# A change to a kernel

A Trainium2 kernel in Tile. Each change is traced through the code before it is run; then its result is given, and at the end why.

## The reference

~~~python
import numpy as np
import jax
import jax.numpy as jnp
def _softmax(x, axis=-1):
    return jax.nn.softmax(x, axis=axis)
def _gelu(x):
    return jax.nn.gelu(x, approximate=True)
def _silu(x):
    return jax.nn.silu(x)
def _sigmoid(x):
    return jax.nn.sigmoid(x)
def _layernorm(x, axis=-1, eps=1e-05):
    m = jnp.mean(x, axis=axis, keepdims=True)
    v = jnp.var(x, axis=axis, keepdims=True)
    return (x - m) / jnp.sqrt(v + eps)
def _scatter_add(tgt, idx, src, axis=0):
    return tgt.at[idx].add(src)
def _segment_sum(src, seg, n):
    return jax.ops.segment_sum(src, seg, n)
kernel_name = 'mk_xattn_ffn_d1_seqx_r8_828e6c'
def setup_inputs(seed: int=0):
    np.random.seed(seed)
    _w = jnp.asarray
    def _rec_inputs():
        import jax
        import jax.numpy as jnp
        _rk = jax.random.key(seed)
        x = 7.22e-05 + 1 * jax.random.normal(jax.random.fold_in(_rk, 1), (64, 128, 128), jnp.float32)
        _lenS = 128 - jax.random.randint(jax.random.fold_in(_rk, 7), (64,), 0, max(1, 128 // 4) + 1, jnp.int32)
        _lenS2 = 77 - jax.random.randint(jax.random.fold_in(_rk, 8), (64,), 0, max(1, 77 // 4) + 1, jnp.int32)
        _ctx_768P = jax.random.normal(jax.random.fold_in(_rk, 11), (64, 16, 96), jnp.float32)
        _ctx_768c = jax.random.dirichlet(jax.random.fold_in(_rk, 511), 0.3 * jnp.ones((16,), jnp.float32), (64, 77))
        _ctx_768t = jnp.einsum('bsk,bkd->bsd', _ctx_768c, _ctx_768P)
        _ctx_768t = _ctx_768t * jax.lax.rsqrt(jnp.mean(jnp.square(_ctx_768t)) + 1e-12) * 0.953939
        ctx_768 = 2.09791e-05 + 1.00001 * (_ctx_768t + 0.3 * jax.random.normal(jax.random.fold_in(_rk, 611), (64, 77, 96), jnp.float32))
        return (x, ctx_768)
    x, ctx_768 = _rec_inputs()
    def _L0_xattn_setup():
        import jax, jax.numpy as jnp
        import numpy as np
        NUM_HEADS = 16
        key = jax.random.key(seed)
        ks = jax.random.split(key, 8)
        dim, cond_dim = (128, 96)
        B, N, condN = (4, 256, 128)
        s = lambda k, shp, fan: jax.random.normal(k, shp, dtype=jnp.float32) * fan ** (-0.5)
        return {'x': jax.random.normal(ks[0], (B, N, dim), dtype=jnp.float32), 'cond': jax.random.normal(ks[1], (B, condN, cond_dim), dtype=jnp.float32), 'q_w': s(ks[2], (dim, dim), dim), 'q_b': jnp.zeros((dim,), jnp.float32), 'kv_w': s(ks[3], (cond_dim, 2 * dim), cond_dim), 'kv_b': jnp.zeros((2 * dim,), jnp.float32), 'proj_w': s(ks[4], (dim, dim), dim), 'proj_b': jnp.zeros((dim,), jnp.float32)}
    _L0_xattn_all = _L0_xattn_setup()
    _L0_xattn_in = {k: v for k, v in _L0_xattn_all.items() if k in ('q_w', 'q_b', 'kv_w', 'kv_b', 'proj_w', 'proj_b')}
    del _L0_xattn_all
    def _L0_ffn_setup():
        import jax, jax.numpy as jnp
        import numpy as np
        E = 8
        K = 2
        D = 128
        H = 4 * D
        EPS = 1e-05
        TEMP = 1.5
        key = jax.random.key(seed)
        ks = jax.random.split(key, 6)
        B, T = (2, 256)
        x = jax.random.normal(ks[0], (B, T, D), dtype=jnp.float32)
        gamma = jnp.ones((D,), dtype=jnp.float32)
        beta = jnp.zeros((D,), dtype=jnp.float32)
        router_w = jax.random.normal(ks[1], (E, D), dtype=jnp.float32) * 0.02
        W1 = jax.random.normal(ks[2], (E, D, H), dtype=jnp.float32) * 0.02
        W2 = jax.random.normal(ks[3], (E, H, D), dtype=jnp.float32) * 0.02
        return {'x': x, 'gamma': gamma, 'beta': beta, 'router_w': router_w, 'W1': W1, 'W2': W2}
    _L0_ffn_all = _L0_ffn_setup()
    _L0_ffn_in = {k: v for k, v in _L0_ffn_all.items() if k in ('gamma', 'beta', 'router_w', 'W1', 'W2')}
    del _L0_ffn_all
    return {'x': x, 'ctx_768': ctx_768, 'L0_xattn_q_w': _L0_xattn_in['q_w'], 'L0_xattn_q_b': _L0_xattn_in['q_b'], 'L0_xattn_kv_w': _L0_xattn_in['kv_w'], 'L0_xattn_kv_b': _L0_xattn_in['kv_b'], 'L0_xattn_proj_w': _L0_xattn_in['proj_w'], 'L0_xattn_proj_b': _L0_xattn_in['proj_b'], 'L0_ffn_gamma': _L0_ffn_in['gamma'], 'L0_ffn_beta': _L0_ffn_in['beta'], 'L0_ffn_router_w': _L0_ffn_in['router_w'], 'L0_ffn_W1': _L0_ffn_in['W1'], 'L0_ffn_W2': _L0_ffn_in['W2']}
def reference(x, ctx_768, L0_xattn_q_w, L0_xattn_q_b, L0_xattn_kv_w, L0_xattn_kv_b, L0_xattn_proj_w, L0_xattn_proj_b, L0_ffn_gamma, L0_ffn_beta, L0_ffn_router_w, L0_ffn_W1, L0_ffn_W2):
    import jax
    import jax.numpy as jnp
    def _L0_xattn_ref(x, cond, q_w, q_b, kv_w, kv_b, proj_w, proj_b):
        import jax, jax.numpy as jnp
        import numpy as np
        NUM_HEADS = 16
        B, N, C = x.shape
        condN = cond.shape[1]
        H = NUM_HEADS
        hd = C // H
        scale = hd ** (-0.5)
        q = (x @ q_w + q_b).reshape(B, N, H, hd).transpose(0, 2, 1, 3)
        kv = (cond @ kv_w + kv_b).reshape(B, condN, 2, H, hd)
        k = kv[:, :, 0].transpose(0, 2, 1, 3)
        v = kv[:, :, 1].transpose(0, 2, 1, 3)
        attn = jnp.einsum('bhnd,bhmd->bhnm', q * scale, k)
        attn = jax.nn.softmax(attn, axis=-1)
        out = jnp.einsum('bhnm,bhmd->bhnd', attn, v)
        out = out.transpose(0, 2, 1, 3).reshape(B, N, C)
        return out @ proj_w + proj_b
    def _L0_ffn_ref(x, gamma, beta, router_w, W1, W2):
        import jax, jax.numpy as jnp
        import numpy as np
        E = 8
        K = 2
        D = 128
        H = 4 * D
        EPS = 1e-05
        TEMP = 1.5
        res = x
        mu = jnp.mean(x, axis=-1, keepdims=True)
        var = jnp.mean(jnp.square(x - mu), axis=-1, keepdims=True)
        xn = (x - mu) * jax.lax.rsqrt(var + EPS) * gamma + beta
        logits = jnp.einsum('btd,ed->bte', xn, router_w)
        probs = jax.nn.softmax(logits / TEMP, axis=-1)
        w, idx = jax.lax.top_k(probs, K)
        wdense = jnp.sum(jax.nn.one_hot(idx, E, dtype=w.dtype) * w[..., None], axis=-2)
        h = jax.nn.silu(jnp.einsum('btd,edf->betf', xn, W1))
        y = jnp.einsum('betf,efd->betd', h, W2)
        out = jnp.einsum('bte,betd->btd', wdense, y)
        return out + res
    x = x + _L0_xattn_ref(_layernorm(x, axis=-1), ctx_768, L0_xattn_q_w, L0_xattn_q_b, L0_xattn_kv_w, L0_xattn_kv_b, L0_xattn_proj_w, L0_xattn_proj_b)
    x = x + _L0_ffn_ref(_layernorm(x, axis=-1), L0_ffn_gamma, L0_ffn_beta, L0_ffn_router_w, L0_ffn_W1, L0_ffn_W2)
    return x
_drawn_inputs = setup_inputs
def setup_inputs(seed=0):
    import zlib
    import numpy as np
    out = dict(_drawn_inputs(seed))
    spreads = {'L0_xattn_q_b': (0.0, 0.347),
     'L0_xattn_kv_b': (0.0, 0.1),
     'L0_xattn_proj_b': (0.0, 0.1),
     'L0_ffn_gamma': (1.0, 0.6),
     'L0_ffn_beta': (0.0, 0.8)}
    factors = {'L0_ffn_router_w': 8.0, 'L0_ffn_W1': 8.0, 'L0_ffn_W2': 8.0}
    for name, (base, spread) in spreads.items():
        noise = np.random.default_rng([zlib.crc32(name.encode()), seed]).standard_normal(out[name].shape)
        drawn = base * np.exp(spread * noise) if base else spread * noise
        out[name] = jnp.asarray(drawn.astype(out[name].dtype))
    for name, factor in factors.items():
        out[name] = (out[name] * factor).astype(out[name].dtype)
    return out
~~~

## The kernel

This version passes the check below. Parts that the changes do not touch are left out, as marked.

~~~python
from contextlib import ExitStack
import concourse.bass as bass
import concourse.tile as tile
from concourse import bass_utils, mybir
from concourse._compat import with_exitstack
from concourse.masks import make_identity, make_upper_triangular
F32 = mybir.dt.float32
F16 = mybir.dt.float16
I32 = mybir.dt.int32
AF = mybir.ActivationFunctionType
ALU = mybir.AluOpType
AX = mybir.AxisListType
PSUM = bass.MemoryType.PSUM
P = 128
NB = 64
NK = 77
NH = 16
HD = 8
CD = 96
NE = 8
HF = 512
G = 4
# ... lines 23 to 33 stand in the diff
def merge(*streams):
    order = [(t, n, f) for n, s in enumerate(streams) for t, f in s]
    order.sort(key=lambda o: (o[0], o[1]))
    for _, _, f in order:
        f()
def over(lo, hi, steps):
    n = len(steps)
    return [(lo + (hi - lo) * (i + 0.5) / n, f) for i, f in enumerate(steps)]
@with_exitstack
def kernel_body(ctx, tc, x, cond, q_w, q_b, kv_w, kv_b, proj_w, proj_b, gamma, beta, router_w, W1, W2, out):
    nc = tc.nc
    scale = float(HD) ** -0.5
    cp = ctx.enter_context(tc.tile_pool(name="const", bufs=1))
    p1 = ctx.enter_context(tc.tile_pool(name="p1", bufs=1))
    p2 = ctx.enter_context(tc.tile_pool(name="p2", bufs=2))
    p3 = ctx.enter_context(tc.tile_pool(name="p3", bufs=3))
    pools = {}
    for tag, n in [(t, n) for t, n in PS.items() if n]:
        pools[tag] = ctx.enter_context(tc.tile_pool(name=f"ps_{tag}", bufs=n, space=PSUM))
    def psum(use, shape, dt, name):
        tag = USE[use]
        return pools[tag].tile(shape, dt, tag=tag, name=name)
    xbt = x.rearrange("b p d -> p b d")
    cbt = cond.rearrange("b p d -> p b d")
    obt = out.rearrange("b p d -> p b d")
    ident = cp.tile([P, P], F32, name="ident")
    make_identity(nc, ident)
    ident16 = cp.tile([P, P], F16, name="ident16")
    nc.vector.tensor_copy(ident16, ident)
    tri = cp.tile([P, P], F16, name="tri")
    make_upper_triangular(nc, tri, val=1.0, diag=False)
    ones16 = cp.tile([P, P], F16, name="ones16")
    nc.vector.memset(ones16, 1.0)
    one1 = cp.tile([1, 1], F32, name="one1")
    nc.vector.memset(one1, 1.0)
    nhalf = cp.tile([P, 1], F32, name="nhalf")
    nc.vector.memset(nhalf, -0.5)
    onesb = cp.tile([P, 4, 32], F32, name="onesb")
# ... lines 72 to 81 stand in the diff
        nc.scalar.dma_start(out=t, in_=src)
        return t
    def brow(src, n, name):
        t = cp.tile([P, n], F32, name=name)
        nc.scalar.dma_start(out=t, in_=src.unsqueeze(0).broadcast_to([P, n]))
        return t
    wq = load([P, P], q_w, "wq")
    wkv = cp.tile([P, 2 * P], F32, name="wkv")
    nc.vector.memset(wkv[CD:P], 0.0)
    nc.scalar.dma_start(out=wkv[0:CD], in_=kv_w)
    nc.scalar.dma_start(out=wkv[CD : CD + 1], in_=kv_b.unsqueeze(0))
    wp = load([P, P], proj_w, "wp")
    qbr = load([1, P], q_b.unsqueeze(0), "qbr")
    rw = load([NE, P], router_w, "rw")
# ... lines 96 to 98 left out
    bps = psum("x", [P, 512], F32, "bps")
    nc.tensor.matmul(bps[:, 0:1], lhsT=qbr, rhs=one1, start=True, stop=True)
    qb = cp.tile([P, 1], F32, name="qb")
    nc.vector.tensor_copy(qb, bps[:, 0:1])
    mskc = cp.tile([P, 1], F32, name="mskc")
    nc.gpsimd.memset(mskc, 0.0)
    for h in range(NH):
        nc.gpsimd.affine_select(
            out=mskc, in_=mskc, compare_op=ALU.not_equal, fill=-1.0, base=-HD * h, pattern=[[0, 1]], channel_multiplier=1
        )
    kbds, qss = [], []
    for n in range(3):
        kbd = cp.tile([P, 4, 4, G * NK], F16, name=f"kbd{n}")
        nc.gpsimd.memset(kbd, 0.0)
        kbds.append(kbd)
        qss.append(cp.tile([P, 4, G * P], F16, name=f"qs{n}"))
    qt = cp.tile([P, 4, G * P], F16, name="qt")
    nc.vector.memset(qt[:, 3, :], 0.0)
    kt = cp.tile([P, 4, G * NK], F16, name="kt")
    nc.vector.tensor_copy(kt[:, 3, :], mskc.broadcast_to([P, G * NK]))
    qds = [nc.dram_tensor(f"q_rows_{n}", (P, 4, G * P), F16).ap() for n in range(2)]
    kds = [nc.dram_tensor(f"k_rows_{n}", (P, 4, G * NK), F16).ap() for n in range(2)]
    rps = psum("x", [P, 512], F32, "rps")
    nc.tensor.transpose(rps[:, 0:NE], rw, ident[0:NE, 0:NE])
    rwt = cp.tile([P, NE], F32, name="rwt")
    nc.vector.tensor_scalar(rwt, rps[:, 0:NE], WS, None, ALU.mult)
# ... lines 125 to 146 stand in the diff
        nc.gpsimd.memset(v, 0.0)
        vpads.append(v)
    pts, cts = [], []
    for i in range(NPT):
        t = cp.tile([P, 4, 4, P], F32, name=f"pt{i}")
        nc.gpsimd.memset(t[64:P], 0.0)
        pts.append(t)
    for i in range(3):
        t = cp.tile([P, G * NK], F32, name=f"ct{i}")
        nc.vector.memset(t[CD:P], 0.0)
        nc.vector.memset(t[CD : CD + 1], 1.0)
        cts.append(t)
    fr = {}
    def front(k):
        d = fr[k] = {}
        b0 = k * G
        def s_load():
            d["x"] = p2.tile([P, G, P], F32, tag="x", name=f"x_{k}")
            nc.sync.dma_start(out=d["x"], in_=xbt[:, b0 : b0 + G, :])
            d["c"] = p2.tile([NK, G, CD], F32, tag="c", name=f"c_{k}")
            nc.sync.dma_start(out=d["c"], in_=cbt[:, b0 : b0 + G, :])
        def s_ctx():
            ps = psum("x", [P, 512], F32, f"cps_{k}")
            for b in range(G):
                nc.tensor.transpose(ps[0:CD, b * NK : (b + 1) * NK], d["c"][:, b, :], ident[0:NK, 0:NK])
            d["ct"] = cts[k % 3]
            nc.scalar.copy(d["ct"][0:CD], ps[0:CD, 0 : G * NK])
# ... lines 174 to 190 left out
        def s_xt():
            ps = psum("x", [P, 512], F32, f"xps_{k}")
            for b in range(G):
                nc.tensor.transpose(ps[:, b * P : (b + 1) * P], d["xn"][:, b, :], ident)
            d["xt"] = p2.tile([P, G * P], F32, tag="xt", name=f"xt_{k}")
# ... lines 196 to 202 left out
        def s_q():
            t, dr = qt, qds[k % 2]
            ps = psum("x", [P, 512], F32, f"qps_{k}")
            nc.tensor.matmul(ps, lhsT=wq, rhs=d["xt"], start=True, stop=True)
# ... lines 207 to 211 left out
        def s_k():
            t, dr = kt, kds[k % 2]
            ps = psum("x", [P, 512], F32, f"kps_{k}")
# ... lines 215 to 224 left out
        def s_v():
            ps = psum("x", [P, 512], F32, f"vps_{k}")
# ... lines 227 to 234 left out
        def s_max(b, g):
            ps = psum("s", [P, 512], F32, f"sps_{k}_{b}_{g}")
            nc.tensor.matmul(
                ps[:, 0 : 4 * NK],
# ... lines 239 to 243 left out
            nc.vector.tensor_reduce(
                d["m"][:, :, g, b], ps[:, 0 : 4 * NK].rearrange("p (i c) -> p i c", c=NK), AX.X, ALU.max
            )
        def s_mt():
            ps = psum("x", [64, P], F16, f"mps_{k}")
            nc.tensor.transpose(ps, d["m"].rearrange("p i g b -> p (i g b)"), ident16)
            mt = p2.tile([64, P], F16, tag="mt", name=f"mt_{k}")
            nc.scalar.copy(mt, ps)
            for i in range(4):
                r = 32 * i + 3
                nc.sync.dma_start(
                    out=d["qs"][r : r + 1].rearrange("o g (b n) -> o (g b) n", n=P), in_=mt[16 * i : 16 * i + 16, :]
                )
        return dict(
            load=[s_load],
            ln=[s_ln],
            qkv=[s_xt, s_ctx, s_k, s_q],
            v=[s_v],
# ... lines 262 to 275 stand in the diff
            d = fr[k]
# ... lines 277 to 284 stand in the diff
            for g in range(4):
                nc.tensor.matmul(
                    ps[:, g, :],
                    lhsT=d["ks"][:, g, i, b * NK : (b + 1) * NK],
                    rhs=d["qs"][:, g, b * P : (b + 1) * P],
                    start=True,
                    stop=True,
                )
            nc.scalar.activation(e["pt", b][0:NK, i], ps, AF.Exp, scale=scale)
        def s_av(b):
            d = fr[k]
            ps = psum("av", [P, 2, P], F32, f"av_{k}_{b}")
            pt = e["pt", b]
            for w in range(2):
                for i in range(4):
                    for j in range(4):
                        nc.tensor.matmul(
                            ps[32 * j : 32 * j + 32, w, :],
# ... lines 303 to 309 left out
            rd = p2.tile([P, P], F32, tag="rd", name=f"rd_{k}_{b}")
            nc.vector.reciprocal(rd, ps[:, 0, :])
            e["ot", b] = p2.tile([P, P], F32, tag="ot", name=f"ot_{k}_{b}")
            nc.vector.tensor_tensor(e["ot", b], ps[:, 1, :], rd, ALU.mult)
        def s_pp(b):
            d = fr[k]
            pp = psum("pp", [P, 512], F32, f"pp_{k}_{b}")
            nc.tensor.matmul(pp[:, 0:P], lhsT=e["ot", b], rhs=wp, start=True, stop=True)
            nc.vector.tensor_tensor(e["x1"][:, b, :], pp[:, 0:P], d["xb"][:, b, :], ALU.add)
            nc.vector.bn_stats(e["st"][:, b, :], e["x1"][:, b, :])
        def s_ln():
            mv = p2.tile([P, G, 2], F32, tag="mv1", name=f"mv1_{k}")
            for b in range(G):
                nc.vector.bn_aggr(mv[:, b, :], e["st"][:, b, :])
            r = p2.tile([P, 6, G], F32, tag="r1", name=f"r1_{k}")
            nb_ = nhalf.broadcast_to([P, G])
            V = nc.vector
            mu, va = mv[:, :, 0], mv[:, :, 1]
            V.tensor_scalar(r[:, 2, :], va, EPS, None, ALU.add)
            with tc.high_priority(HP):
                nc.gpsimd.tensor_tensor(r[:, 0, :], r[:, 2, :], nb_, ALU.pow)
            V.tensor_tensor(r[:, 3, :], r[:, 0, :], va, ALU.mult)
            V.tensor_tensor(r[:, 3, :], r[:, 3, :], r[:, 0, :], ALU.mult)
            V.tensor_scalar(r[:, 3, :], r[:, 3, :], EPS, None, ALU.add)
            with tc.high_priority(HP):
                nc.gpsimd.tensor_tensor(r[:, 1, :], r[:, 3, :], nb_, ALU.pow)
            V.tensor_scalar(r[:, 2, :], r[:, 0, :], 1.0, None, ALU.add)
            V.scalar_tensor_tensor(r[:, 3, :], mu, -1.0, r[:, 0, :], ALU.mult, ALU.mult)
            V.tensor_tensor(r[:, 4, :], r[:, 0, :], r[:, 1, :], ALU.mult)
# ... lines 339 to 345 stand in the diff
            for b in range(G):
                x1 = e["x1"][:, b, :]
                nc.scalar.activation(
                    base[:, b, :], x1, AF.Identity, bias=r[:, 3, b : b + 1], scale=r[:, 2, b : b + 1]
                )
            with tc.high_priority(HP):
                nc.gpsimd.tensor_tensor(xf, xf, gab.unsqueeze(1).broadcast_to([P, G, P]), ALU.mult)
            with tc.high_priority(HP):
                nc.gpsimd.tensor_tensor(xf, xf, beb.unsqueeze(1).broadcast_to([P, G, P]), ALU.add)
# ... lines 355 to 361 stand in the diff
                    nc.tensor.transpose(ps[:, b, a, :], xs[:, b, a, :], ident16)
            xt = p2.tile([P, G, 2, P], F16, tag="xft", name=f"xft_{k}")
            nc.scalar.copy(xt, ps)
            pl = psum("f", [P, 512], F32, f"lgp_{k}")
            for b in range(G):
                o = pl[:, b * NE : (b + 1) * NE]
# ... lines 368 to 580 stand in the diff
    def put(lo, hi, fs):
        steps.append(over(lo, hi, fs))
    for k in range(NG):
        f, b_ = fronts[k], backs[k]
        s_ = float(k)
        put(s_ + AT["load"], s_ + AT["load"] + 0.1, f["load"])
        put(s_ + AT["ln"], s_ + AT["ln"] + 0.1, f["ln"])
        put(s_ + AT["qkv"], s_ + AT["qkv"] + 0.3, f["qkv"])
        put(s_ + AT["v"], s_ + AT["v"] + 0.1, f["v"])
        put(s_ + AT["mx"], s_ + AT["mx2"], f["mx"])
        put(s_ + AT["mt"], s_ + AT["mt"] + 0.05, f["mt"])
        put(s_ + AT["ln1"], s_ + AT["ln1"] + 0.1, b_["ln"])
        put(s_ + AT["lg"], s_ + AT["lg"], b_["lg"])
    for n in range(NB + 2):
        at = []
        for q in range(4):
            if n < NB:
                at.append(lambda n=n, q=q: backs[n // G]["st"](n % G, q))
            if q == 1 and 0 < n <= NB:
                at.append(lambda n=n: backs[(n - 1) // G]["av"]((n - 1) % G))
# ... lines 601 to 621 stand in the diff
    "ctx_768",
    "L0_xattn_q_w",
    "L0_xattn_q_b",
    "L0_xattn_kv_w",
    "L0_xattn_kv_b",
    "L0_xattn_proj_w",
    "L0_xattn_proj_b",
    "L0_ffn_gamma",
# ... lines 630 to 634 left out
_OUTS = [((NB, P, P), "float32")]
def kernel(**inputs):
# ... lines 637 to 643 left out
    for name in _INS:
        a = _np.ascontiguousarray(inputs[name])
        arrays[f"in_{name}_dram"] = a
        args.append(nc.dram_tensor(f"in_{name}_dram", a.shape, _mybir.dt.from_np(a.dtype), kind="ExternalInput").ap())
    for i, (shape, dtype) in enumerate(_OUTS):
        dt = _mybir.dt.from_np(_np.dtype(dtype))
        args.append(nc.dram_tensor(f"out_{i}_dram", shape, dt, kind="ExternalOutput").ap())
# ... lines 651 to 654 left out
~~~

## The check

Each version is built for the chip and then run in the instruction-level simulator with its race detector on. The run must end, and the outputs must be finite and agree with the reference within bounds. A version can fail by a data race, a semaphore race, a deadlock, NaN or inf, wrong values, a read of memory that it has not written, or a refusal by the build. The simulator fills memory that was never written with NaN and refuses most reads of bytes that still belong to an earlier tile. Tile gives a tile its slot at its first write; tiles of one tag take their slots in the order in which the code first writes them, while other ready work may be reordered; a deadlock over slots is found when the kernel is built.

## Change 1, to the kernel above

~~~diff
--- before.py
+++ after.py
@@ -23,11 +23,13 @@
 NG = NB // G
 EPS = 1e-5
 WS = 64.0
-CHUNKS = [3, 4, 4, 3, 2]
-NBASE = 10
-NXS = 7
+CHUNKS = [8, 7, 1]
+NBASE = 12
+NXS = 3
+NW = 4
+NX = 3
 NPT = 2
-AT = dict(load=-3.0, ln=-2.4, qkv=-1.7, v=-0.75, mx=-0.95, mx2=-0.25, mt=-0.2, ln1=1.35, lg=1.65, route=1.7, sc=1.6, fd=0.1, cd=1.0, tail=2.0)
+AT = dict(load=-3.0, ln=-2.4, qkv=-1.7, v=-0.75, mx=-0.95, mx2=-0.25, mt=-0.2, ln1=1.35, lg=1.65, route=1.7, sc=0.4, fd=0.1, pace=0.09, wl=3.0, xl=2.0, cg=0.02, cd=0.25)
 HP = 1
 PS = dict(av=1, s=3, mm=2, st=2)
 USE = dict(av="av", pp="mm", s="s", x="mm", f="mm", st="st", h="s", d="s", y="s")
@@ -72,10 +74,33 @@
     nc.vector.memset(onesb, 0.0)
     for i in range(4):
         nc.vector.memset(onesb[0:NK, i, 8 * i : 8 * i + 8], 1.0)
-    tmax = max(2 * G * c + 7 for c in CHUNKS)
+    ck, starts, chunk_of = {}, [], []
+    for c, n in enumerate(CHUNKS):
+        starts.append(sum(CHUNKS[:c]))
+        chunk_of += [c] * n
+        upto = [8 * i + 1 for i in range(n - 1)] + [8 * n + 7]
+        ck[c] = dict(n=n, cap=n * G * P + P, steps=[v - u for u, v in zip([0] + upto, upto)], xs={}, base={})
+    tmax = max(max(C["steps"]) for C in ck.values())
     io_e = cp.tile([P, NE], F32, name="io_e")
     nc.gpsimd.iota(io_e, pattern=[[-1, NE]], base=NE, channel_multiplier=0, allow_small_or_imprecise_dtypes=True)
-    io_t = cp.tile([1, tmax, NE], F32, name="io_t")
+    cbase, cdone = [], []
+    for c in range(len(CHUNKS)):
+        t = cp.tile([P, NE], F32, name=f"cbase{c}")
+        nc.gpsimd.iota(t, pattern=[[ck[c]["cap"], NE]], base=0, channel_multiplier=0, allow_small_or_imprecise_dtypes=True)
+        cbase.append(t)
+        t = cp.tile([P, NE + 1], F32, name=f"cdone{c}")
+        nc.gpsimd.iota(
+            t, pattern=[[ck[c]["cap"] // P, NE + 1]], base=0, channel_multiplier=0, allow_small_or_imprecise_dtypes=True
+        )
+        cdone.append(t)
+    io_tok = cp.tile([P, G], F32, name="io_tok")
+    nc.gpsimd.iota(io_tok, pattern=[[2 * P, G]], base=0, channel_multiplier=2, allow_small_or_imprecise_dtypes=True)
+    tri9 = cp.tile([P, NE + 1, NE + 1], F32, name="tri9")
+    nc.gpsimd.memset(tri9, 1.0)
+    nc.gpsimd.affine_select(
+        out=tri9, in_=tri9, compare_op=ALU.is_ge, fill=0.0, base=0, pattern=[[P, NE + 1], [-1, NE + 1]], channel_multiplier=0
+    )
+    io_t = cp.tile([P, tmax, NE], F32, name="io_t")
     nc.gpsimd.iota(io_t, pattern=[[1, tmax], [0, NE]], base=0, channel_multiplier=0, allow_small_or_imprecise_dtypes=True)
     def load(shape, src, name):
         t = cp.tile(shape, F32, name=name)
@@ -125,22 +150,31 @@
     rwh = cp.tile([P, 2, NE], F16, name="rwh")
     nc.vector.tensor_copy(rwh[:, 0, :], rwt)
     nc.vector.tensor_tensor(rwh[:, 1, :], rwt, rwh[:, 0, :], ALU.subtract)
-    w1t = nc.dram_tensor("w1_split", (NE * P, 2 * HF), F16).ap()
-    disp = [nc.dram_tensor(f"disp_{i}", (tmax * P, 2 * P), F16).ap() for i in range(2)]
-    ybuf = [nc.dram_tensor(f"yexp_{i}", (tmax * P, P), F32).ap() for i in range(2)]
-    zt = cp.tile([P, 2 * P], F16, name="zt")
+    wt = nc.dram_tensor("w_rows", (NE * P, 2 * HF), F32).ap()
+    disp = [nc.dram_tensor(f"disp_{c}", (NE * C["cap"] + 7 * P, P + 2), F32).ap() for c, C in ck.items()]
+    ytok = [nc.dram_tensor(f"ytok_{c}", (2 * C["n"] * G * P, P), F32).ap() for c, C in ck.items()]
+    zt = cp.tile([P, P + 2], F32, name="zt")
     nc.vector.memset(zt, 0.0)
+    nc.vector.memset(zt[:, P : P + 1], float(4 * NB * P))
     def prep_expert(e):
-        w32 = p3.tile([P, HF], F32, tag="w2", name=f"w32_{e}")
+        w32 = p2.tile([P, HF], F32, tag="w32", name=f"w32_{e}")
         nc.sync.dma_start(out=w32, in_=W1[e])
-        wh = p3.tile([P, 2, HF], F16, tag="w1", name=f"wh_{e}")
-        nc.scalar.activation(wh[:, 0, :], w32, AF.Copy, scale=WS)
-        nc.vector.scalar_tensor_tensor(wh[:, 1, :], w32, WS, wh[:, 0, :], ALU.mult, ALU.subtract)
-        nc.sync.dma_start(out=w1t[e * P : (e + 1) * P, :], in_=wh.rearrange("p a f -> p (a f)"))
-    def zero_disp(i):
+        wh = p2.tile([P, 2 * HF], F32, tag="w1", name=f"wh_{e}", bufs=NW)
+        w16 = wh[:, 0:HF].bitcast(F16)
         nc.sync.dma_start(
-            out=disp[i].rearrange("(t p) d -> p t d", p=P), in_=zt.unsqueeze(1).broadcast_to([P, tmax, 2 * P])
+            out=wh[:, HF : 2 * HF].rearrange("p (c d) -> p c d", d=P),
+            in_=W2[e].rearrange("(c f) d -> f c d", f=P),
         )
+        nc.scalar.activation(w16[:, 0:HF], w32, AF.Copy, scale=WS)
+        nc.vector.scalar_tensor_tensor(w16[:, HF : 2 * HF], w32, WS, w16[:, 0:HF], ALU.mult, ALU.subtract)
+        nc.sync.dma_start(out=wt[e * P : (e + 1) * P, :], in_=wh)
+    def zero_tail(c):
+        n = NE * ck[c]["cap"]
+        i = nc.sync.dma_start(
+            out=disp[c][n : n + 7 * P, :].rearrange("(t p) d -> p t d", p=P), in_=zt.unsqueeze(1).broadcast_to([P, 7, P + 2])
+        ).ins
+        tc.add_to_no_dep_group(f"sc{c}", i)
+        ck[c]["wr", 0] = [i]
     vpads = []
     for i in range(2):
         v = cp.tile([P, G, 4, 4, 32], F32, name=f"vpad{i}")
@@ -262,14 +296,6 @@
             mx=[lambda b=b, g=g: s_max(b, g) for b in range(G) for g in range(4)],
             mt=[s_mt],
         )
-    ck = {c: dict(nb=G * n, nt=2 * G * n + 7) for c, n in enumerate(CHUNKS)}
-    def chunk_tiles(c):
-        nb = ck[c]["nb"]
-        ck[c].update(
-            lg=p2.tile([P, nb, NE], F32, tag="lg", name=f"lg_{c}"),
-            xs={},
-            base={},
-        )
     def back(k, c, kc):
         e = {}
         def s_st(b, i):
@@ -277,8 +303,6 @@
             if i == 0:
                 e["pt", b] = pts[(k * G + b) % NPT]
                 if b == 0:
-                    if kc == 0:
-                        chunk_tiles(c)
                     e["x1"] = p2.tile([P, G, P], F32, tag="x1", name=f"x1_{k}")
                     e["st"] = p2.tile([P, G, 6], F32, tag="st1", name=f"st1_{k}")
             ps = psum("st", [NK, 4, P], F32, f"stp_{k}_{b}_{i}")
@@ -339,7 +363,8 @@
             V.tensor_tensor(r[:, 5, :], r[:, 3, :], r[:, 1, :], ALU.mult)
             xf = p2.tile([P, G, P], F32, tag="xf", name=f"xf_{k}")
             base = ck[c]["base"][kc] = p2.tile([P, G, P], F32, tag="base", name=f"base_{k}", bufs=NBASE)
-            xs = ck[c]["xs"][kc] = p2.tile([P, G, 2, P], F16, tag="xs", name=f"xs_{k}", bufs=NXS)
+            ck[c]["xs"][kc] = p2.tile([P, G, P + 2], F32, tag="xs", name=f"xs_{k}", bufs=NXS)
+            xs = ck[c]["xs"][kc][:, :, 0:P].bitcast(F16).rearrange("p b (a d) -> p b a d", a=2)
             for b in range(G):
                 x1 = e["x1"][:, b, :]
                 nc.scalar.activation(xf[:, b, :], x1, AF.Identity, bias=r[:, 5, b : b + 1], scale=r[:, 4, b : b + 1])
@@ -355,7 +380,7 @@
             nc.vector.tensor_copy(xs[:, :, 0, :], xf)
             nc.vector.tensor_tensor(xs[:, :, 1, :], xf, xs[:, :, 0, :], ALU.subtract)
         def s_lg():
-            xs = ck[c]["xs"][kc]
+            xs = ck[c]["xs"][kc][:, :, 0:P].bitcast(F16).rearrange("p b (a d) -> p b a d", a=2)
             ps = psum("f", [P, G, 2, P], F16, f"xfp_{k}")
             for b in range(G):
                 for a in range(2):
@@ -368,213 +393,241 @@
                 nc.tensor.matmul(o, lhsT=xt[:, b, 0, :], rhs=rwh[:, 0, :], start=True, stop=False)
                 nc.tensor.matmul(o, lhsT=xt[:, b, 0, :], rhs=rwh[:, 1, :], start=False, stop=False)
                 nc.tensor.matmul(o, lhsT=xt[:, b, 1, :], rhs=rwh[:, 0, :], start=False, stop=True)
-            nc.vector.tensor_copy(
-                ck[c]["lg"][:, kc * G : (kc + 1) * G, :].rearrange("p b e -> p (b e)"), pl[:, 0 : G * NE]
-            )
+            lg = ck[c]["lg", kc] = p2.tile([P, G, NE], F32, tag="lg", name=f"lg_{k}")
+            nc.vector.tensor_copy(lg.rearrange("p b e -> p (b e)"), pl[:, 0 : G * NE])
         return dict(st=s_st, av=s_av, pp=s_pp, ln=[s_ln], lg=[s_lg])
-    def route(c):
+    def route(k, c, kc):
         C = ck[c]
-        nb, nt = C["nb"], C["nt"]
         V = nc.vector
-        def t3(name, tag, dt=F32):
-            return p1.tile([P, nb, NE], dt, tag=tag, name=f"{name}_{c}")
-        def t2(name, dt=F32):
-            return p1.tile([P, nb], dt, tag=name, name=f"{name}_{c}")
+        def t4(name):
+            return p1.tile([P, 2, G, NE], F32, tag=name, name=f"{name}_{k}")
+        def t2(name, shape=(P, G), dt=F32):
+            return p1.tile(list(shape), dt, tag=name, name=f"{name}_{k}")
         def bc(a):
-            return a.unsqueeze(2).broadcast_to([P, nb, NE])
-        pref = io_e.unsqueeze(1).broadcast_to([P, nb, NE])
-        lg = C["lg"]
-        hot, pr = [], []
-        oh = p1.tile([P, 2, nb, NE], F32, tag="oh", name=f"oh_{c}")
-        mx = p1.tile([P, 2, nb], F32, tag="mx", name=f"mx_{c}")
-        cur = lg
+            return a.unsqueeze(2).broadcast_to([P, G, NE])
+        if kc == 0:
+            C["run"] = cbase[c][:, :]
+            C["done"] = cdone[c][:, :]
+        pref = io_e.unsqueeze(1).broadcast_to([P, G, NE])
+        lg = C["lg", kc]
+        oh, tmp, cur = t4("oh"), t4("tmp"), lg
+        mx, f2 = t2("mx", (P, 2, G)), t2("f2", (P, 2, G))
         for j in range(2):
             V.tensor_reduce(mx[:, j, :], cur, AX.X, ALU.max)
-            q = t3(f"q{j}", "ta")
+            q = tmp[:, j]
             V.tensor_tensor(q, cur, bc(mx[:, j, :]), ALU.is_ge)
             V.tensor_tensor(q, q, pref, ALU.mult)
-            f = t2(f"f{j}")
-            V.tensor_reduce(f, q, AX.X, ALU.max)
-            V.tensor_tensor(oh[:, j], q, bc(f), ALU.is_ge)
+            V.tensor_reduce(f2[:, j, :], q, AX.X, ALU.max)
+            V.tensor_tensor(oh[:, j], q, bc(f2[:, j, :]), ALU.is_ge)
             if j == 0:
-                cur = t3("cur", "tb")
+                cur = t2("cur", (P, G, NE))
                 V.scalar_tensor_tensor(cur, oh[:, 0], -1e30, lg, ALU.mult, ALU.add)
-        ex = t3("ex", "tc")
+        tail = C["xs"][kc][:, :, P : P + 2]
+        V.tensor_copy(tail[:, :, 1], f2[:, 0, :])
+        V.tensor_scalar(tail[:, :, 0], io_tok, float(2 * kc * G * P), None, ALU.add)
+        both = t2("both", (P, G, NE), F16)
+        V.tensor_tensor(both, oh[:, 0], oh[:, 1], ALU.add)
+        pr = psum("f", [P, 512], F32, f"rank_{k}")
+        n = G * NE
+        for b in range(G):
+            for a in range(b + 1):
+                nc.tensor.matmul(
+                    pr[:, b * NE : (b + 1) * NE], lhsT=ones16 if a < b else tri, rhs=both[:, a, :], start=a == 0, stop=a == b
+                )
+        for b in range(G):
+            nc.tensor.matmul(
+                pr[:, n : n + NE], lhsT=ones16, rhs=both[:, b, :], start=b == 0, stop=b == G - 1
+            )
+        pos = t2("pos", (P, G, NE))
+        V.tensor_tensor(
+            pos,
+            pr[:, 0:n].rearrange("p (b e) -> p b e", e=NE),
+            C["run"][:, 0:NE].unsqueeze(1).broadcast_to([P, G, NE]),
+            ALU.add,
+        )
+        run = p2.tile([P, NE], F32, tag="run", name=f"run_{k}")
+        V.tensor_tensor(run, C["run"][:, 0:NE], pr[:, n : n + NE], ALU.add)
+        C["run"] = run
+        V.tensor_tensor(tmp, oh, pos.unsqueeze(1).broadcast_to([P, 2, G, NE]), ALU.mult)
+        V.tensor_reduce(f2, tmp, AX.X, ALU.add)
+        idx = C["idx", kc] = p2.tile([P, 2, G], I32, tag="idx", name=f"idx_{k}")
+        V.tensor_copy(idx, f2)
+        ex = t2("ex", (P, G, NE))
         V.tensor_tensor(ex, lg, bc(mx[:, 0, :]), ALU.subtract)
         nc.scalar.activation(ex, ex, AF.Exp, scale=1.0 / (1.5 * WS))
+        last = kc == C["n"] - 1
+        N = C["steps"][kc]
+        ci = p1.tile([P, NE], I32, tag="ci", name=f"ci_{k}")
+        if last:
+            C["zrow"] = p2.tile([1, NE], I32, tag="zrow", name=f"zrow_{k}")
+            V.tensor_copy(C["zrow"], run[0:1, :])
+            V.tensor_scalar(ci, run, 127.0, None, ALU.add)
+        else:
+            V.tensor_copy(ci, run)
+        V.tensor_scalar(ci, ci, 7, None, ALU.arith_shift_right)
+        full = p1.tile([P, NE + 1], F32, tag="full", name=f"full_{k}")
+        V.tensor_copy(full[:, 0:NE], ci)
+        V.tensor_copy(full[:, NE : NE + 1], cdone[c][:, NE : NE + 1])
+        av = p1.tile([P, NE + 1], F32, tag="avl", name=f"avl_{k}")
+        V.tensor_tensor(av, full, C["done"], ALU.subtract)
+        sq = p1.tile([P, NE + 1, NE + 1], F32, tag="sq", name=f"sq_{k}")
+        V.tensor_tensor(sq, tri9, av.unsqueeze(1).broadcast_to([P, NE + 1, NE + 1]), ALU.mult)
+        cum = p1.tile([P, NE + 1], F32, tag="cum", name=f"cum_{k}")
+        V.tensor_reduce(cum, sq, AX.X, ALU.add)
+        cmp_ = p1.tile([P, tmax, NE], F32, tag="cmp", name=f"cmp_{k}")
+        cm = cmp_[:, 0:N, :]
+        V.tensor_tensor(cm, io_t[:, 0:N, :], cum[:, 0:NE].unsqueeze(1).broadcast_to([P, N, NE]), ALU.is_ge)
+        ef = p1.tile([P, tmax], F32, tag="ef", name=f"ef_{k}")
+        V.tensor_reduce(ef[:, 0:N], cm, AX.X, ALU.add)
+        sel = C["sel", kc] = p2.tile([P, 2, tmax], I32, tag="sel", name=f"sel_{k}", bufs=3)
+        es = C["es", kc] = p2.tile([P, tmax], F32, tag="es", name=f"es_{k}", bufs=3)
+        V.tensor_scalar(es[:, 0:N], ef[:, 0:N], -1.0, float(NE), ALU.mult, ALU.add)
+        V.tensor_scalar(sel[:, 0, 0:N], ef[:, 0:N], float(NE - 1), float(P), ALU.min, ALU.mult)
+        val = p1.tile([P, NE + 1], F32, tag="val", name=f"val_{k}")
+        V.tensor_tensor(val, full, cum, ALU.subtract)
+        dl = p1.tile([P, NE], F32, tag="dl", name=f"dl_{k}")
+        V.tensor_tensor(dl, val[:, 1 : NE + 1], val[:, 0:NE], ALU.subtract)
+        V.tensor_tensor(cm, cm, dl.unsqueeze(1).broadcast_to([P, N, NE]), ALU.mult)
+        V.tensor_reduce(ef[:, 0:N], cm, AX.X, ALU.add)
+        V.tensor_tensor(ef[:, 0:N], ef[:, 0:N], io_t[:, 0:N, 0], ALU.add)
+        V.tensor_scalar(sel[:, 1, 0:N], ef[:, 0:N], val[:, 0:1], float(P), ALU.add, ALU.mult)
+        if not last:
+            mc = p1.tile([P, NE + 1], F32, tag="mc", name=f"mc_{k}")
+            V.tensor_scalar(mc, cum, float(N), None, ALU.min)
+            done = p2.tile([P, NE + 1], F32, tag="done", name=f"done_{k}")
+            V.tensor_tensor(done, C["done"], mc, ALU.add)
+            V.tensor_tensor(done[:, 1:NE], done[:, 1:NE], mc[:, 0 : NE - 1], ALU.subtract)
+            V.tensor_copy(done[:, NE : NE + 1], cdone[c][:, NE : NE + 1])
+            C["done"] = done
         sm = t2("sm")
         V.tensor_reduce(sm, ex, AX.X, ALU.add)
         V.reciprocal(sm, sm)
-        C["w"] = p2.tile([P, 2, nb], F32, tag="w", name=f"w_{c}", bufs=3)
-        t = t3("t", "ta")
-        for j in range(2):
-            V.tensor_tensor(t, ex, oh[:, j], ALU.mult)
-            s = t2(f"s{j}")
-            V.tensor_reduce(s, t, AX.X, ALU.add)
-            V.scalar_tensor_tensor(C["w"][:, j, :], s, 1.0 / (2.0 * WS), sm, ALU.mult, ALU.mult)
-        both = t3("both", "both", F16)
-        V.tensor_tensor(both, oh[:, 0], oh[:, 1], ALU.add)
-        pr_ = psum("f", [P, 512], F32, f"rank_{c}")
-        bf = both.rearrange("p b e -> p (b e)")
-        n = nb * NE
-        nc.tensor.matmul(pr_[:, 0:n], lhsT=tri, rhs=bf, start=True, stop=True)
-        nc.tensor.matmul(pr_[:, 256 : 256 + n], lhsT=ones16, rhs=bf, start=True, stop=True)
-        ca, cb = t3("ca", "tb"), t3("cb", "td")
-        V.memset(ca[:, 0:1, :], 0.0)
-        tot = pr_[:, 256 : 256 + n].rearrange("p (b e) -> p b e", e=NE)
-        V.tensor_copy(ca[:, 1:nb, :], tot[:, 0 : nb - 1, :])
-        sft = 1
-        while sft < nb:
-            V.tensor_copy(cb[:, 0:sft, :], ca[:, 0:sft, :])
-            V.tensor_tensor(cb[:, sft:nb, :], ca[:, sft:nb, :], ca[:, 0 : nb - sft, :], ALU.add)
-            ca, cb = cb, ca
-            sft *= 2
-        cnt = p1.tile([P, NE], F32, tag="cnt", name=f"cnt_{c}")
-        V.tensor_tensor(cnt, tot[:, nb - 1, :], ca[:, nb - 1, :], ALU.add)
-        ci = p1.tile([P, NE], I32, tag="ci", name=f"ci_{c}")
-        V.tensor_scalar(ci, cnt, 127.0, None, ALU.add)
-        V.tensor_scalar(ci, ci, 7, None, ALU.arith_shift_right)
-        a, b = (p1.tile([P, NE], F32, tag=f"te{i}", name=f"te{i}_{c}") for i in range(2))
-        tl = p1.tile([P, NE], F32, tag="tl", name=f"tl_{c}")
-        V.tensor_copy(tl, ci)
-        V.tensor_copy(a, ci)
-        for s_ in (1, 2, 4):
-            V.tensor_copy(b[:, 0:s_], a[:, 0:s_])
-            V.tensor_tensor(b[:, s_:NE], a[:, s_:NE], a[:, 0 : NE - s_], ALU.add)
-            a, b = b, a
-        ss = p1.tile([P, NE], F32, tag="ss", name=f"ss_{c}")
-        V.tensor_tensor(ss, a, tl, ALU.subtract)
-        V.tensor_scalar(ss, ss, 128.0, None, ALU.mult)
-        pos = t3("pos", "te")
-        V.tensor_tensor(pos, pr_[:, 0:n].rearrange("p (b e) -> p b e", e=NE), ca, ALU.add)
-        V.tensor_tensor(pos, pos, ss.unsqueeze(1).broadcast_to([P, nb, NE]), ALU.add)
-        C["idx"] = p2.tile([P, 2, nb], I32, tag="idx", name=f"idx_{c}", bufs=3)
-        for j in range(2):
-            V.tensor_tensor(t, pos, oh[:, j], ALU.mult)
-            f = t2(f"pf{j}")
-            V.tensor_reduce(f, t, AX.X, ALU.add)
-            V.tensor_copy(C["idx"][:, j, :], f)
-        te = p1.tile([1, nt, NE], F32, tag="tcmp", name=f"tcmp_{c}")
-        V.tensor_tensor(te, io_t[:, 0:nt, :], a[0:1, :].unsqueeze(1).broadcast_to([1, nt, NE]), ALU.is_ge)
-        ef = p1.tile([1, nt], F32, tag="ef", name=f"ef_{c}")
-        V.tensor_reduce(ef, te, AX.X, ALU.add)
-        V.tensor_scalar(ef, ef, float(NE - 1), None, ALU.min)
-        C["eid"] = p2.tile([1, nt], I32, tag="eid", name=f"eid_{c}")
-        V.tensor_copy(C["eid"], ef)
-    def scatter(c):
-        S = []
+        V.tensor_tensor(tmp, oh, ex.unsqueeze(1).broadcast_to([P, 2, G, NE]), ALU.mult)
+        V.tensor_reduce(f2, tmp, AX.X, ALU.add)
+        w = C["w", kc] = p2.tile([P, 2, G], F32, tag="w", name=f"w_{k}", bufs=NG)
+        V.scalar_tensor_tensor(w, f2, 1.0 / (2.0 * WS), sm.unsqueeze(1).broadcast_to([P, 2, G]), ALU.mult, ALU.mult)
+    def scatter(k, c, kc):
         C = ck[c]
+        W = f"sc{c}"
         def one(b, j):
             i = nc.gpsimd.indirect_dma_start(
-                out=disp[c % 2][0 : C["nt"] * P, :],
-                out_offset=bass.IndirectOffsetOnAxis(ap=C["idx"][:, j, b : b + 1], axis=0),
-                in_=C["xs"][b // G][:, b % G].rearrange("p a d -> p (a d)"),
+                out=disp[c][0 : NE * C["cap"], :],
+                out_offset=bass.IndirectOffsetOnAxis(ap=C["idx", kc][:, j, b : b + 1], axis=0),
+                in_=C["xs"][kc][:, b, :],
                 in_offset=None,
             ).ins
-            if b or j:
-                tc.declare_no_dep(i, group=f"sc{c}", reason="every slot is written by one token")
-            tc.add_to_no_dep_group(f"sc{c}", i)
-        for b in range(C["nb"]):
-            for j in range(2):
-                S.append(lambda b=b, j=j: one(b, j))
-        return S
-    def ffn(c):
-        S = []
+            tc.declare_no_dep(i, group=W, reason="every slot is written by one token")
+            tc.declare_no_dep(i, group=f"ld{c}", reason="loads before this read full tiles of earlier tokens")
+            tc.add_to_no_dep_group(W, i)
+            tc.add_to_no_dep_group(f"{W}_{kc}", i)
+            C.setdefault(("wr", kc), []).append(i)
+        return [lambda b=b, j=j: one(b, j) for b in range(G) for j in range(2)]
+    def pad(c):
         C = ck[c]
-        nt = C["nt"]
-        e = {}
-        def s_w(t):
-            ev = nc.sync.value_load(C["eid"][0:1, t : t + 1], min_val=0, max_val=NE - 1)
-            e["w1", t] = p3.tile([P, 2, 4, P], F16, tag="w1", name=f"w1_{c}_{t}")
-            nc.sync.dma_start(out=e["w1", t].rearrange("p a c f -> p (a c f)"), in_=w1t[bass.ds(ev * P, P), :])
-            e["w2", t] = p3.tile([P, 4, P], F32, tag="w2", name=f"w2_{c}_{t}")
-            nc.sync.dma_start(
-                out=e["w2", t], in_=W2.rearrange("e f d -> (e f) d")[bass.ds(ev * HF, HF), :].rearrange("(c f) d -> f c d", f=P)
+        W = f"sc{c}"
+        kc = C["n"] - 1
+        def one(e):
+            r = nc.sync.value_load(C["zrow"][0:1, e : e + 1], min_val=0, max_val=NE * C["cap"] - P)
+            i = nc.sync.dma_start(out=disp[c][bass.ds(r, P), :], in_=zt).ins
+            tc.declare_no_dep(i, group=W, reason="rows past the last token of an expert")
+            tc.declare_no_dep(i, group=f"ld{c}", reason="loads before this read full tiles")
+            tc.add_to_no_dep_group(W, i)
+            tc.add_to_no_dep_group(f"{W}_{kc}", i)
+            C.setdefault(("wr", kc), []).append(i)
+        return [lambda e=e: one(e) for e in range(NE)]
+    sync_dep = mybir.DependencyInfo(mybir.DependencyClass.Sync, mybir.DependencyReason.DATA)
+    ft = []
+    for c in range(len(CHUNKS)):
+        u = 0
+        for kc, n in enumerate(ck[c]["steps"]):
+            for t in range(n):
+                ft.append(dict(c=c, kc=kc, t=t, n=len(ft), end=(kc == ck[c]["n"] - 1 and t == n - 1)))
+    def ffn(F):
+        c, kc, t, n = F["c"], F["kc"], F["t"], F["n"]
+        C = ck[c]
+        hi = (NE * C["cap"] // P + 7) * P
+        e = F
+        def s_w():
+            ev = nc.sync.value_load(C["sel", kc][0:1, 0, t : t + 1], min_val=0, max_val=(NE - 1) * P)
+            e["w"] = p2.tile([P, 2 * HF], F32, tag="w1", name=f"w1_{n}", bufs=NW)
+            nc.sync.dma_start(out=e["w"], in_=wt[bass.ds(ev, P), :])
+        def s_x():
+            rv = nc.sync.value_load(C["sel", kc][0:1, 1, t : t + 1], min_val=0, max_val=hi - P)
+            e["xd"] = p2.tile([P, P + 2], F32, tag="xd", name=f"xd_{n}", bufs=NX)
+            i = nc.sync.dma_start(out=e["xd"], in_=disp[c][bass.ds(rv, P), :]).ins
+            for q in range(kc + 1, C["n"]):
+                tc.declare_no_dep(i, group=f"sc{c}_{q}", reason="a full tile of earlier tokens")
+            if t == 0:
+                for q in range(kc + 1):
+                    for w in C.get(("wr", q), []):
+                        tc.add_manual_dep(i, w.name, sync_dep, reason="rows of the tile")
+            tc.add_to_no_dep_group(f"ld{c}", i)
+        def s_t():
+            ps = psum("d", [P, 2, P], F16, f"dps_{n}")
+            x16 = e["xd"][:, 0:P].bitcast(F16)
+            for a in range(2):
+                nc.tensor.transpose(ps[:, a, :], x16[:, a * P : (a + 1) * P], ident16)
+            e["yi"] = p2.tile([P, 1], I32, tag="yi", name=f"yi_{n}", bufs=4)
+            nc.vector.scalar_tensor_tensor(
+                e["yi"], e["xd"][:, P + 1 : P + 2], C["es", kc][:, t : t + 1], e["xd"][:, P : P + 1], ALU.not_equal, ALU.add
             )
-        def s_x(u):
-            n = min(4, nt - u)
-            e["xd", u] = p2.tile([P, 4, 2 * P], F16, tag="xd", name=f"xd_{c}_{u}")
-            nc.sync.dma_start(
-                out=e["xd", u][:, 0:n, :], in_=disp[c % 2][u * P : (u + n) * P, :].rearrange("(t p) d -> p t d", p=P)
-            )
-        def s_t(t):
-            if t == 0:
-                for u in range(min(3, nt)):
-                    s_w(u)
-                s_x(0)
-            if t + 3 < nt:
-                s_w(t + 3)
-            if t % 4 == 0 and t + 4 < nt:
-                s_x(t + 4)
-            xd = e["xd", t - t % 4]
-            ps = psum("d", [P, 2, P], F16, f"dps_{c}_{t}")
-            for a in range(2):
-                nc.tensor.transpose(ps[:, a, :], xd[:, t % 4, a * P : (a + 1) * P], ident16)
-            e["xt", t] = p2.tile([P, 2, P], F16, tag="dxt", name=f"dxt_{c}_{t}")
-            nc.scalar.copy(e["xt", t], ps)
-        def s_h(t):
-            w1 = e["w1", t]
-            xt = e["xt", t]
-            h = psum("h", [P, 4, P], F32, f"h_{c}_{t}")
+            e["xt"] = p2.tile([P, 2, P], F16, tag="dxt", name=f"dxt_{n}")
+            nc.scalar.copy(e["xt"], ps)
+        def s_h():
+            w1 = e["w"][:, 0:HF].bitcast(F16).rearrange("p (a c f) -> p a c f", a=2, f=P)
+            xt = e["xt"]
+            h = psum("h", [P, 4, P], F32, f"h_{n}")
             for f in range(4):
                 nc.tensor.matmul(h[:, f, :], lhsT=w1[:, 0, f, :], rhs=xt[:, 0, :], start=True, stop=False)
                 nc.tensor.matmul(h[:, f, :], lhsT=w1[:, 0, f, :], rhs=xt[:, 1, :], start=False, stop=False)
                 nc.tensor.matmul(h[:, f, :], lhsT=w1[:, 1, f, :], rhs=xt[:, 0, :], start=False, stop=True)
-            th = p2.tile([P, 4, P], F32, tag="th", name=f"th_{c}_{t}")
+            th = p2.tile([P, 4, P], F32, tag="th", name=f"th_{n}")
             nc.scalar.activation(th, h, AF.Tanh, scale=0.5 / WS)
-            e["hs", t] = p2.tile([P, 4, P], F32, tag="hs", name=f"hs_{c}_{t}")
-            nc.vector.scalar_tensor_tensor(e["hs", t], th, 1.0, h, ALU.add, ALU.mult)
-        def s_y(t):
-            hs = e["hs", t]
-            w2 = e["w2", t]
-            if t % 4 == 0:
-                e["ys"] = p2.tile([P, 4, P], F32, tag="ys", name=f"ys_{c}_{t}")
-            ps = psum("y", [P, P], F32, f"yps_{c}_{t}")
+            e["hs"] = p2.tile([P, 4, P], F32, tag="hs", name=f"hs_{n}")
+            nc.vector.scalar_tensor_tensor(e["hs"], th, 1.0, h, ALU.add, ALU.mult)
+        def s_y():
+            w2 = e["w"][:, HF : 2 * HF].rearrange("p (c d) -> p c d", d=P)
+            ps = psum("y", [P, P], F32, f"yps_{n}")
             for f in range(4):
-                nc.tensor.matmul(ps, lhsT=hs[:, f, :], rhs=w2[:, f, :], start=(f == 0), stop=(f == 3))
-            ys = e["ys"]
-            nc.scalar.copy(ys[:, t % 4, :], ps)
-            if t % 4 == 3 or t == nt - 1:
-                n = t % 4 + 1
-                t0 = t - t % 4
-                nc.sync.dma_start(
-                    out=ybuf[c % 2][t0 * P : (t0 + n) * P, :].rearrange("(t p) d -> p t d", p=P), in_=ys[:, 0:n, :]
-                )
-        def nop():
-            pass
-        for t in range(nt + 2):
-            S.append((lambda t=t: s_t(t)) if t < nt else nop)
-            S.append((lambda t=t: s_h(t - 1)) if 0 < t <= nt else nop)
-            S.append((lambda t=t: s_y(t - 2)) if t > 1 else nop)
-        return S
+                nc.tensor.matmul(ps, lhsT=e["hs"][:, f, :], rhs=w2[:, f, :], start=(f == 0), stop=(f == 3))
+            ys = p2.tile([P, P], F32, tag="ys", name=f"ys_{n}", bufs=NX)
+            nc.scalar.copy(ys, ps)
+            rows = 2 * C["n"] * G * P
+            i = nc.gpsimd.indirect_dma_start(
+                out=ytok[c],
+                out_offset=bass.IndirectOffsetOnAxis(ap=e["yi"], axis=0),
+                in_=ys,
+                in_offset=None,
+                bounds_check=rows - 1,
+                oob_is_err=False,
+            ).ins
+            tc.declare_no_dep(i, group=f"y{c}", reason="every row goes to a slot of its own")
+            tc.add_to_no_dep_group(f"y{c}", i)
+        return dict(w=s_w, x=s_x, t=s_t, h=s_h, y=s_y)
     def combine(c):
         S = []
         C = ck[c]
         e = {}
-        def one(b):
-            if b % G == 0:
-                e["o"] = p2.tile([P, G, P], F32, tag="o", name=f"o_{c}_{b}")
-            g = p2.tile([P, 2, P], F32, tag="g", name=f"g_{c}_{b}", bufs=4)
-            for j in range(2):
-                nc.gpsimd.indirect_dma_start(
-                    out=g[:, j, :],
-                    out_offset=None,
-                    in_=ybuf[c % 2][0 : C["nt"] * P, :],
-                    in_offset=bass.IndirectOffsetOnAxis(ap=C["idx"][:, j, b : b + 1], axis=0),
-                )
-            t = p2.tile([P, P], F32, tag="cmb", name=f"cmb_{c}_{b}")
-            w = C["w"]
-            nc.vector.scalar_tensor_tensor(t, g[:, 0, :], w[:, 0, b : b + 1], C["base"][b // G][:, b % G, :], ALU.mult, ALU.add)
-            nc.vector.scalar_tensor_tensor(e["o"][:, b % G, :], g[:, 1, :], w[:, 1, b : b + 1], t, ALU.mult, ALU.add)
-            if b % G == G - 1:
-                bb = starts[c] * G + b - G + 1
-                nc.sync.dma_start(out=obt[:, bb : bb + G, :], in_=e["o"])
-        for b in range(C["nb"]):
-            S.append(lambda b=b: one(b))
+        def s_g(kc):
+            e["g", kc] = p2.tile([P, G, 2, P], F32, tag="g", name=f"g_{c}_{kc}")
+            nc.sync.dma_start(
+                out=e["g", kc].rearrange("p b j d -> p b (j d)"),
+                in_=ytok[c][2 * kc * G * P : 2 * (kc + 1) * G * P, :].rearrange("(b p j) d -> p b (j d)", p=P, j=2),
+            )
+        def s_o(kc, b):
+            if b == 0:
+                e["o"] = p2.tile([P, G, P], F32, tag="o", name=f"o_{c}_{kc}")
+            g, w = e["g", kc][:, b], C["w", kc]
+            t = p2.tile([P, P], F32, tag="cmb", name=f"cmb_{c}_{kc}_{b}")
+            nc.vector.scalar_tensor_tensor(t, g[:, 0, :], w[:, 0, b : b + 1], C["base"][kc][:, b, :], ALU.mult, ALU.add)
+            nc.vector.scalar_tensor_tensor(e["o"][:, b, :], g[:, 1, :], w[:, 1, b : b + 1], t, ALU.mult, ALU.add)
+            if b == G - 1:
+                b0 = (starts[c] + kc) * G
+                nc.sync.dma_start(out=obt[:, b0 : b0 + G, :], in_=e["o"])
+        for kc in range(C["n"]):
+            S.append(lambda kc=kc: s_g(kc))
+            S += [lambda kc=kc, b=b: s_o(kc, b) for b in range(G)]
         return S
-    starts = [sum(CHUNKS[:c]) for c in range(len(CHUNKS))]
-    ends = [starts[c] + CHUNKS[c] - 1 for c in range(len(CHUNKS))]
-    chunk_of = [c for c, n in enumerate(CHUNKS) for _ in range(n)]
     fronts = [front(k) for k in range(NG)]
     backs = [back(k, chunk_of[k], k - starts[chunk_of[k]]) for k in range(NG)]
     steps = []
@@ -601,21 +654,35 @@
             if q == 0 and n > 1:
                 at.append(lambda n=n: backs[(n - 2) // G]["pp"]((n - 2) % G))
         put(n / G, (n + 1) / G, at)
-    put(0.0, 0.3, [lambda i=i: zero_disp(i) for i in range(2)])
-    put(0.3, 2.3, [lambda e=e: prep_expert(e) for e in range(NE)])
-    route_at = [ends[c] + AT["route"] for c in range(len(CHUNKS))]
-    sc_len = [AT["sc"] * CHUNKS[c] / 4.0 for c in range(len(CHUNKS))]
-    f_at = []
-    for c in range(len(CHUNKS)):
-        f_at.append(max([route_at[c] + sc_len[c] + AT["fd"]] + [t + 0.3 for t in f_at[-1:]]))
-    f_at.append(f_at[-1] + AT["tail"])
-    for c in range(len(CHUNKS)):
-        r = route_at[c]
-        put(r, r, [lambda c=c: route(c)])
-        put(r + 0.02, r + 0.02 + sc_len[c], scatter(c))
-        put(f_at[c], f_at[c + 1], ffn(c))
-        e_ = f_at[c + 1] + 0.02
-        put(e_, e_ + AT["cd"] * CHUNKS[c] / 4.0, combine(c))
+    put(0.0, 0.3, [lambda i=i: zero_tail(i) for i in range(len(CHUNKS))])
+    put(0.3, 2.0, [lambda e=e: prep_expert(e) for e in range(NE)])
+    avail = {}
+    for k in range(NG):
+        c = chunk_of[k]
+        kc = k - starts[c]
+        r = k + AT["route"]
+        put(r, r, [lambda k=k, c=c, kc=kc: route(k, c, kc)])
+        put(r + 0.02, r + 0.02 + AT["sc"], scatter(k, c, kc))
+        if kc == ck[c]["n"] - 1:
+            put(r + 0.03, r + 0.05, pad(c))
+        avail[c, kc] = r
+    p = -1e9
+    for F in ft:
+        S = ffn(F)
+        a = avail[F["c"], F["kc"]]
+        p = max(a + AT["sc"] + AT["fd"], p + AT["pace"])
+        d = AT["pace"]
+        pw = max(a + 0.01, p - AT["wl"] * d)
+        px = max(a + 0.03 + AT["sc"], p - AT["xl"] * d)
+        put(pw, pw, [S["w"]])
+        put(px, px, [S["x"]])
+        put(p, p, [S["t"]])
+        put(p + d * 1.01, p + d * 1.01, [S["h"]])
+        put(p + d * 2.02, p + d * 2.02, [S["y"]])
+        if F["end"]:
+            q = p + 2.1 * d + AT["cg"]
+            n = CHUNKS[F["c"]]
+            put(q, q + AT["cd"] * n, combine(F["c"]))
     merge(*steps)
 _INS = [
     "x",
~~~

### Trace

1. The diff, hunk by hunk.
- Constants: `CHUNKS = [8, 7, 1]`, `NBASE = 12`, `NXS = 3`, `NW = 4`, `NX = 3`, new `AT` times.
- Constants tiles: `ck` with `cap` and `steps`; `cbase`, `cdone`, `io_tok`, `tri9`, and `io_t` on 128 partitions.
- DRAM: `w_rows`, one `disp_c` and one `ytok_c` per chunk; `zt` is F32 with a token word; `prep_expert`, `zero_tail`.
- `xs` becomes F32 [P, G, 130], bitcast to F16; `lg` is per group.
- `route` runs per group with `run`, `done`, `sel`, `es`, `idx`, `w`; `scatter`, `pad`, `ffn`, `combine` are rewritten with no-dep groups and manual deps.
- Schedule: tiles paced 0.09 apart, combine after the last tile of a chunk.

2. Chunk arithmetic. For n=8, `upto` is 1, 9, ..., 49, 71, so `steps` is [1, 8, 8, 8, 8, 8, 8, 22]. For n=7 it is [1, 8, 8, 8, 8, 8, 22]; for n=1 it is [15]. One group makes 2·4·128 = 1024 entries, or 8 tiles. After kc+1 groups the full tiles number at least 8(kc+1) − 7 = 8kc+1, which equals `upto`, so a non-final step never lacks tiles. At the last step 64 entries' worth of tiles plus at most 7 partials give 71. The totals agree.

3. Regions. `cap` = 8·512+128 = 4224 rows = 33 tiles in chunk 0. A token picks an expert once, so at most 4096 rows are used. `pad` writes [count, count+128), inside the region, and `max_val=NE * C["cap"] - P` covers the extreme. Those rows are disjoint from scattered rows. `zt[:, P : P + 1]` holds 32768, above `rows - 1` = 8191, and `oob_is_err=False` drops such rows. This closes.

4. Slots. Is `w1` a deadlock? `s_w(n+4)` is placed at p+0.09, while `s_y(n)`, the last reader of w_n, is at p+0.182. The wait belongs only to that load; `s_h(n)` and `s_y(n)` need nothing behind it in the same tag, and other ready work may pass it. The last `prep_expert` is at 0.3+1.7·7.5/8 = 1.894, and the first `s_w` is at 1.93, so the tag order is sound and all of `wt` is written before. For `xd`, `s_x(n+3)` is at p+0.09 after `s_t(n)` at p.

5. `base` with 12 slots: chunk 0 tiles start at 9.2 for kc=7 and end at 9.2+21·0.09 = 11.09. The combine starts at 11.3 and finishes group 0 by 11.55. `base_12` is first written at 13.35. `sel_7` is last read at 10.91 and `es_7` at 11.09 (3 slots each), and `sel_10` is written at 11.7. `xs_k` is scattered by k+2.12, and `xs_{k+3}` comes at k+4.35. Combine 1 and combine 2 interleave near 19.7: g_1_5 is last read at about 19.77, and g_1_6 is third in line at 19.82. No cycle.

6. Rank. `pr` column group b gets `ones16` for a<b and `tri` for a=b, `start` only at a=0. Groups run one after another to their stop, so a later start clearing the bank's bits loses no open sum. The totals sit at column 32 onward, in disjoint columns. `pos` adds `C["run"]`, which starts at e·cap. The scatter index is right.

7. Tile choice. `full` is floor(run/128), or floor((run+127)/128) on the last group of a chunk, absolute in tiles; `av = full - done`; `sq = tri9 * av`; `cum[i]` is the sum over j of `tri9[i, j]*av[j]`. The later use, `io_t >= cum[e]` counted over e, needs `cum[e]` = av_0+...+av_e, so `tri9` must be 1 exactly where j ≤ i.

8. What does `tri9` hold? The builder is `compare_op=ALU.is_ge, fill=0.0, base=0, pattern=[[P, NE + 1], [-1, NE + 1]], channel_multiplier=0`. The convention can be read from the passing `mskc` loop: the value is base + channel_multiplier·partition + step·index, the input is kept where the comparison holds and the fill is put elsewhere. Here the value is 128·i − j. Row i=0 keeps j=0 only. Row i=1 has 128−j, at least 120, so it keeps all nine columns. Rows 2 to 8 do also. So the matrix is not triangular: `cum[0]` = av_0, and `cum[1]` to `cum[8]` all equal the total T.

9. Could the broadcast order hide this? `av.unsqueeze(1)` repeats along i and carries j innermost, and `tensor_reduce` over X sums j. The row index is i, as assumed. Nothing later repairs it.

10. First trip, k=0, N=1. Of 1024 entries in 8 experts, T is at least 1. If av_0 ≥ 1, then t=0 gives ef=0, the right tile. If av_0 = 0, then ef=1, and the tile is t + full[1] − T. With full[1]=34 and T=4 for instance, that is tile 30, in expert 0's region and never written.

11. Middle and last trips. For t<av_0, expert 0 is served. For av_0 ≤ t < T, `ef`=1 and the tile index is t + full[1] − T, always below full[1]. For t ≥ T, ef=8 and the tail tile is read. `done` for entries 2 to 7 adds `mc[e] - mc[e-1]` = 0. No tile of experts 2 to 7 is ever loaded. Entry 1 absorbs the rest. The sum of `done` stays right, so T stays at most 22 at the last step of chunk 0, and the index stays at or above 33−22 = 11. `value_load` bounds hold: there is no out-of-range row.

12. What do those loads bring? Tiles just below 33 in chunk 0 are past expert 0's tokens unless it holds nearly every token; `zero_tail` fills only rows from NE·cap, and `pad` only 128 rows after the count. Those rows hold NaN from the fill. The loads into `xd` read those rows.

13. Independent of that, `ytok` is written only through `yi` of loaded rows. A token's slot is its `P` word plus the `not_equal` flag for its second choice. Tokens routed to experts 2 to 7 get no write in that slot, unless a wrong tile happens to name it, which it cannot, since its row lies in an unloaded region. `s_g` loads all of `ytok[c]`, and `s_o` multiplies and adds those values into `o`. There is no initial fill of `ytok`, so those slots hold NaN.

14. Races. Loads declare no dependence on groups q>kc. The wrong indices stay below full[1], made of groups up to kc, or in expert 0's unused rows, so no concurrent writer is evident. `add_manual_dep` on t==0 covers earlier scatters; later tiles keep tracked dependencies on groups up to kc. `combine` reads `ytok` under ordinary tracking.

15. Weighing. Legality and slots show no earlier stop, and the new tiles are small except `w1`, whose total cannot be formed with lines left out. The `tri9` stride is wrong on every schedule, for any routing that uses experts 2 to 7. Because the skipped and misread rows are never-written DRAM, the symptom should be NaN rather than merely finite wrong values; an explicit refusal of the unwritten read is the second candidate. Forecast: the run ends in NaN.

Verdict before the run: it produces NaN or inf (chance of passing: 4 in 100).

### Result

The version produced NaN or inf.

~~~text
NonfiniteError: disp_0 has 16640 nan elements, 100%
~~~

## Trying a fix

Step 8 already found this fault in `tri9`. The message's 16640 elements are 128 rows of `P + 2` = 130 words: one `s_x` load from `disp_0`, wholly unwritten, at a tile index computed from the wrong `cum`. The row step must be 1.

~~~diff
--- before.py
+++ after.py
@@ -99,5 +99,5 @@
     nc.gpsimd.memset(tri9, 1.0)
     nc.gpsimd.affine_select(
-        out=tri9, in_=tri9, compare_op=ALU.is_ge, fill=0.0, base=0, pattern=[[P, NE + 1], [-1, NE + 1]], channel_multiplier=0
+        out=tri9, in_=tri9, compare_op=ALU.is_ge, fill=0.0, base=0, pattern=[[1, NE + 1], [-1, NE + 1]], channel_multiplier=0
     )
     io_t = cp.tile([P, tmax, NE], F32, name="io_t")
~~~

With value i − j the mask keeps j ≤ i, so `cum` is a true prefix sum and `t + full[e] - cum[e]` names a filled tile of expert e. Past the total it stays within the seven zeroed tail tiles. No tile or space changes. The risk left is a second fault hidden by the early stop: ordering of loads against scatters, or the `ytok` rows. The recounted indices and bounds agree, which favours a pass. Chance of passing: 88 in 100.

The patched version passed the check.

The pass confirms that row step 1 lets the run end with finite, matching outputs and no reported race; the patched version was not run on a chip. The patch cures the fault in the mask, adds no order and gives up nothing of the change. The hidden second fault that the forecast allowed for did not appear. Building the prefix by log-step adds, as the old `route` did, would be another place to mend.

## Why change 1 failed

The rule that decides the case is that `affine_select` evaluates base, plus channel multiplier times partition, plus step times index over the free dimensions, and keeps the input where the comparison holds; here the base and the channel multiplier are 0. A triangle over i and j therefore needs i − j. The rule's comparison, base and partition term come from the `mskc` loop that step 8 reads. That loop's pattern has step 0, so the term in the free index is borne out by the patch instead. The fill with NaN is the simulator's. Before the change no such mask was needed: the old `route` formed its prefix by log-step adds.

A chip would be harmed too: by the code's arithmetic, stale rows are computed and no tile of experts 2 to 7 is fetched. Not run.

The trace in hindsight. The forecast was right. Step 8 decided it by evaluating 128·i − j row by row, and steps 10 to 12 carried it to unwritten rows of `disp_0`.

Step 2 says "64 entries' worth of tiles": eight groups hold 8192 entries, that is 64 tiles; its 71 stands. Step 5 says `base_12` "is first written at 13.35": `over` places a single step at its middle, 13.40, and likewise `xs_{k+3}` at k+4.40; both closures hold.

Step 11's "there is no out-of-range row" was worked out for chunk 0 only and is false for chunk 2. There `cap` is 5 tiles, so with one tile each in experts 0 and 1 and T = 11, t = 1 gives tile 1 + 6 − 11 = −4, below the `min_val=0` of `s_x`. In the same example t = 5 gives tile 0, expert 0's own rows with expert 1's `es`. The `not_equal` flag of a token whose first choice is expert 0 then names its second slot, so step 13's "which it cannot" is false too. A token with both choices among experts 2 to 7 still gets no write.

Step 13's NaN in `ytok` follows from the code but was not seen, since the run stopped at `disp_0`. The slot doubts of steps 4 and 5 are settled by the build, which change 1 already passed. Step 14's claim about races at the wrong indices stays open, since the patched version does not load those tiles. Step 15 calls the new tiles small except `w1`, but the new `g` is also 4 KiB per partition and buffer, as large as one buffer of `w1`.

To carry over. When a triangular mask is built over two free dimensions by `affine_select`, evaluate the affine value for the first two rows; a row step larger than the column range leaves every later row full, and prefix sums built on it become totals.
